# A change to a kernel

A Trainium2 kernel in raw Bass. Each change is traced through the code before it is run; then its result is given, and at the end why.

## The inputs

The reference program's inputs, by name, type and shape:

~~~text
L0_attn_x: float32 [8, 512, 128]
L0_attn_W1q: float32 [128, 128]
L0_attn_b1q: float32 [128]
L0_attn_W2q: float32 [128, 128]
L0_attn_b2q: float32 [128]
L0_attn_W1k: float32 [128, 128]
L0_attn_b1k: float32 [128]
L0_attn_W2k: float32 [128, 128]
L0_attn_b2k: float32 [128]
L0_attn_W1v: float32 [128, 128]
L0_attn_b1v: float32 [128]
L0_attn_W2v: float32 [128, 128]
L0_attn_b2v: float32 [128]
L0_attn_ln_w: float32 [128]
L0_attn_ln_b: float32 [128]
L0_ffn_w_gate: float32 [352, 128]
L0_ffn_w_up: float32 [352, 128]
L0_ffn_w_down: float32 [128, 352]
L1_attn_Wq: float32 [128, 1024]
L1_attn_bq: float32 [1024]
L1_attn_Wk: float32 [128, 64]
L1_attn_bk: float32 [64]
L1_attn_Wv: float32 [128, 64]
L1_attn_bv: float32 [64]
L1_attn_Wo: float32 [1024, 128]
L1_attn_bo: float32 [128]
L1_ffn_Wg: float32 [128, 8]
L1_ffn_bg: float32 [8]
L1_ffn_W1: float32 [8, 128, 512]
L1_ffn_b1: float32 [8, 512]
L1_ffn_W2: float32 [8, 512, 128]
L1_ffn_b2: float32 [8, 128]
~~~

## The kernel

This version passes the check below. Parts that the changes do not touch are left out, as marked.

~~~python
from contextlib import ExitStack
import numpy as np
import concourse.bass as bass
from concourse import mybir
F32 = mybir.dt.float32
F32R = mybir.dt.float32r
U32 = mybir.dt.uint32
ALU = mybir.AluOpType
ACT = mybir.ActivationFunctionType
X = mybir.AxisListType.X
P = 128
EPS = 1e-5
BLOCK = 16
# ... lines 14 to 27 stand in the diff
    def __init__(self, engine, semaphore):
        self.engine, self.semaphore, self.count = engine, semaphore, 0
    def __call__(self, instruction):
        instruction.then_inc(self.semaphore, 1)
        self.count += 1
        self.engine.wait_ge(self.semaphore, self.count)
class Step:
    def __init__(self, kind, r, k, g=None, t=None, m=None):
        self.kind, self.r, self.k, self.g, self.t, self.m = kind, r, k, g, t, m
def two_layers(nc, a, out):
    NB, S, D = a["L0_attn_x"].shape
    TT = S // P
    I0 = a["L0_ffn_w_gate"].shape[0]
    DK = a["L1_attn_Wk"].shape[1]
    H = a["L1_attn_Wq"].shape[1] // DK
    E = a["L1_ffn_Wg"].shape[1]
    HID = a["L1_ffn_W1"].shape[2]
    HC = HID // P
    IC = -(-I0 // P)
    IW = [min(P, I0 - P * c) for c in range(IC)]
    NBI, NBD = I0 // BLOCK, D // BLOCK
    SCALE0 = 1.0 / float(np.sqrt(np.float32(D * 256)))
    SCALE1 = 1.0 / float(np.sqrt(DK))
    assert (D, DK, TT, HC, E) == (P, 64, 4, 4, 8) and H % 4 == 0
# ... lines 52 to 54 left out
    SLOTS = E * ZONE + S
    ROW = P + 1
    LANDING = 1 + 2 * TOKENS + TILES * S
    ATT = H * TT
    LAG = 3
# ... lines 60 to 66 stand in the diff
    SMALL = 4
    OUTB = 2
    WT, XT, YT, YM = 4, 2, 2, 3
    INSERT = {15: 8, 19: 8, 23: 7}
    assert sum(INSERT.values()) == TILES
    FIRST_BEFORE = 45
    LAST_AFTER = ATT + 6
    DIRECT = 12
    INVERSE_AT = {DIRECT: 58, DIRECT + 1: 62, DIRECT + 2: 65, DIRECT + 3: 67}
    LAST_NORM_AT = {8: 60, 9: 61, 10: 63, 11: 64, 12: 64, 13: 65, 14: 66, 15: 67}
    LAST_WO_AT = [None, ATT + 1, ATT + 4]
    WO_AT = [ATT - 10, ATT + 21]
    BO_AT = ATT - 8
    NORM_AT = [TT * (GROUP * (o // GROUP) + 7 + (o % GROUP) // 2) + 1 + 2 * (o % 2) for o in range(H)]
    L0_AT = {1: -8, 2: -7, 3: -5, 4: -5, 5: -3, 6: -2, 7: -1, 8: -1, 9: 1, 10: 2, 13: 2, 14: 3, 15: 4, 16: 4,
             17: 8, 19: 16, 20: 17, 21: 24, 22: 25, 23: 32, 24: 33, 25: 38, 26: 39, 27: 41}
    L0_SLOTS = 29
    L0_DVE = [-14, -11, -11, -10, -7, -6, -4, -2, 0, 0, 9, 10, 13, 17, 18, 21, 25, 26, 29, 30, 30, 31, 32,
              33, 34, 37, 38, 39, 40, 42, 43, 44, 44]
    X_LOAD_AT = 45
    BEGIN_AT = {46: "xt", 48: "k", 50: "vg", 58: "rk"}
    GATE_EXP_AT = 51
    GATE_CUTS = [52, 53, 55, 56]
# ... lines 90 to 94 left out
    steps = [Step("pre", -1, k) for k in range(FIRST_BEFORE, ATT)]
    g_of, tile_at, count, tile = {}, {}, 0, 0
    for r in range(NB):
        for k in range(ATT):
            steps.append(Step("o", r, k, count))
            g_of[r, k] = count
            count += 1
            for _ in range(INSERT.get(k, 0) if r == NB - 1 else 0):
                tile_at[tile] = count // HC
                for m in range(HC):
                    steps.append(Step("ye", r, k, count, tile, m))
# ... lines 106 to 108 left out
    for k in range(ATT, LAST_AFTER):
        steps.append(Step("post", NB - 1, k, LAST + k - ATT))
    by_g = {st.g: st for st in steps if st.g is not None}
    group_of = {H * r + h: g_of[r, TT * h] // TT for r in range(NB) for h in range(H)}
# ... lines 113 to 116 left out
    def evacuated(st):
        if st.g is None or st.g % TT != 3:
# ... lines 119 to 121 left out
    def tile_events(st):
        if st.g is None or st.g % TT != 1:
# ... lines 124 to 126 left out
    def row_steps(st):
        if st.kind == "ye":
            return []
        return [(r, k) for r, k in ((st.r - 1, st.k + ATT), (st.r, st.k)) if 0 <= r and (k < ATT or r == NB - 1 or st.r > r)]
    def head_events(st):
        if st.kind not in ("pre", "o"):
            return []
        h, c = divmod(st.k, TT)
# ... lines 135 to 152 stand in the diff
        return LAST_WO_AT[part]
    def norm_at(r):
        at_ = dict(enumerate(NORM_AT))
        if r == NB - 1:
            at_ = {**at_, **LAST_NORM_AT}
        return at_
    def project_events(st):
        return [("wo", r, part) for r, k in row_steps(st) for part in range(3) if k == wo_at(r, part)]
    def l0_events(st):
        if st.kind not in ("pre", "o"):
            return []
        return [("l0", n, s) for n, k in ((st.r + 1, st.k), (st.r + 2, st.k - ATT)) if 0 < n < NB
                for s, at in L0_AT.items() if at == k]
    def begin_events(st):
        if st.kind not in ("pre", "o") or st.r + 1 >= NB or st.k not in BEGIN_AT:
# ... lines 168 to 176 left out
        }.get(s, [])
    TURN_WEIGHT = {3: 0, 5: 1, 9: 2}
    def weight_uses(s):
        return [("wt", TURN_WEIGHT[s], c) for c in range(IC)] if s in TURN_WEIGHT else []
    small_order = [u for s in range(L0_SLOTS) for u in l0_uses(0, s) + weight_uses(s)]
# ... lines 182 to 188 stand in the diff
    y_rows = nc.dram_tensor("y_rows", [LANDING, P], F32, kind="Internal").ap()
    w_rows = nc.dram_tensor("w_rows", [E, P, 4, HID], F32, kind="Internal").ap()
    scratch_s = nc.dram_tensor("sums_scratch", [GROUP, S], F32, kind="Internal").ap()
    scratch_r = nc.dram_tensor("inverse_scratch", [GROUP, S], F32, kind="Internal").ap()
    ctx = ExitStack()
    with ctx:
        def sb(name, shape, dt=F32):
# ... lines 196 to 202 stand in the diff
        w0 = sb("w0", [P, 6, P])
        wg0, wu0 = sb("wg0", [P, I0]), sb("wu0", [P, I0])
        wd0 = sb("wd0", [P, IC, P])
        b0 = sb("b0", [P, 5])
        b2v_row, lnw_row, lnb_row = sb("b2v_row", [P, P]), sb("lnw_row", [P, P]), sb("lnb_row", [P, P])
        bo_row = sb("bo_row", [P, P])
        bq, bk = sb("bq", [P, H]), sb("bk", [P, 1])
        bv_row, bg_row = sb("bv_row", [P, DK]), sb("bg_row", [P, E])
        ident, causal = sb("ident", [P, P]), sb("causal", [P, P])
        before, every = sb("before", [P, P]), sb("every", [P, P])
# ... lines 213 to 225 left out
        inv_d = over("inv_d", [P, H - DIRECT, S], 0)
# ... lines 227 to 229 left out
        q_hh, q_lm = sb("q_hh", [P, HEADS, S], F32R), sb("q_lm", [P, HEADS, S], F32R)
# ... lines 231 to 236 left out
        x_h, x_l = sb("x_h", [P, 2, S], F32R), sb("x_l", [P, 2, S], F32R)
# ... lines 238 to 245 left out
        raw = sb("raw", [P, RAW, S])
        on = sb("on", [P, H // 4, S])
# ... lines 248 to 277 left out
        split_h, split_l = sem("split_h"), sem("split_l")
# ... lines 279 to 281 left out
        small_full = [sem(f"small_full{i}") for i in range(SMALL)]
        small_free = [sem(f"small_free{i}") for i in range(SMALL)]
# ... lines 284 to 287 left out
        k_rounded, xh_done, qh_done = sem("k_rounded"), sem("xh_done"), sem("qh_done")
# ... lines 289 to 307 left out
        def copies(w):
            return [w[..., d, :] for d in range(2)]
# ... lines 310 to 314 left out
        def read_out(eng, name):
            i, n = ring.at(name)
            eng.wait_ge(small_free[i], n + 1)
        def filled(eng, name):
            i, n = ring.at(name)
            eng.wait_ge(small_full[i], n + 1)
            return ps_small[i], small_free[i]
# ... lines 322 to 328 left out
        def _(sp):
            def early(dst, src):
                sp.dma_start(dst, src).then_inc(w_l0, 16)
# ... lines 332 to 335 left out
            for n, (dst, src) in enumerate(((stage_gate, a["L0_ffn_w_gate"]), (stage_up, a["L0_ffn_w_up"]))):
                full = P * (IC - 1)
                sp.dma_start(dst[:, 0:full].rearrange("p (c k) -> p c k", c=IC - 1),
                             src[0:full, :].rearrange("(c p) k -> p c k", p=P)).then_inc(w_fp4[n], 16)
                sp.dma_start(dst[0:IW[-1], full:], src[full:, :]).then_inc(w_fp4[n], 16)
# ... lines 341 to 348 left out
            for n in range(2):
                sp.dma_start(raw[:, n, :], a["L1_attn_Wq"][:, n * 512:(n + 1) * 512]).then_inc(w_q[n], 16)
            def stage_expert(j):
# ... lines 352 to 354 left out
                src = a["L1_ffn_W2"][e].rearrange("(c p) f -> p c f", p=P) if second else a["L1_ffn_W1"][e]
                dst = stage[:, j % 4, :]
                sp.dma_start(dst.rearrange("p (c f) -> p c f", c=HC) if second else dst, src).then_inc(w_staged[j % 4], 16)
# ... lines 358 to 360 left out
            def store_m(gp_):
                read_out(sp, ("mt", gp_))
                at_ = (2 * gp_) % HEADS
# ... lines 364 to 369 left out
            def sums_and_inverses(r, k):
# ... lines 371 to 373 left out
                if c == 0 and 2 <= h <= GROUP * groups + 1:
# ... lines 375 to 378 left out
                    sp.dma_start(scratch_s[gh % GROUP][None, :], raw[DK:DK + 1, gh % RAW, :]).then_inc(sums_stored, 16)
# ... lines 380 to 384 left out
                four = r * (H // GROUP) + h // GROUP - 1
                if c == 1 and h >= 6 and h % GROUP == 2 and h // GROUP <= groups:
                    for i in range(2):
                        sp.wait_ge(inv_loaded[i], four * (GROUP // 2) * 16)
                    sp.wait_ge(inverted, four + 1)
                    sp.dma_start(scratch_r.rearrange("g (p n) -> (g p) n", p=P // GROUP), sums[:])\
                      .then_inc(inverse_stored, 16)
                    sp.wait_ge(inverse_stored, (four + 1) * 16)
# ... lines 393 to 435 left out
            for st in steps:
# ... lines 437 to 450 left out
                if st.kind in ("o", "ye") and st.r == NB - 1:
                    if st.kind == "o" and st.k == 0:
# ... lines 453 to 456 left out
                    if st.kind == "o" and st.k == 9:
                        for t in range(XT):
                            load_tile_rows(t)
                    here, c = divmod(st.g, TT)
# ... lines 461 to 468 left out
                    if st.kind == "o":
# ... lines 470 to 477 left out
        def _(pool):
# ... lines 479 to 502 left out
            for i in range(2):
                pool.memset(v_w[:, i, :, DK:], 1.0)
            pool.iota(tile_no[:], [[1, TILES]], 0, 0, allow_small_or_imprecise_dtypes=True).then_inc(consts, 1)
            pool.iota(zone_at[:], [[ZONE, E]], 0, 0, allow_small_or_imprecise_dtypes=True).then_inc(consts, 1)
            pool.iota(ahead[:, 0, :], [[ZONE, E]], 0, 0, allow_small_or_imprecise_dtypes=True).then_inc(consts, 1)
            pool.iota(spare[:], [[S, TILES], [1, TT]], 1 + 2 * TOKENS, TT, allow_small_or_imprecise_dtypes=True).then_inc(consts, 1)
            pool.memset(part_h[:].bitcast(F32), 0.0).then_inc(consts, 1)
            pool.wait_ge(split_h, 1)
            for hi, lo in zip(copies(wk_h), copies(wk_l)):
                pool.tensor_tensor(lo, stage_k, hi.bitcast(F32), ALU.subtract)
# ... lines 513 to 520 stand in the diff
                    pool.dma_start(x_rows[E * ZONE:, :].rearrange("(p i) c -> p (i c)", p=P), zeros).then_inc(zeroed[0], 16)
                for e in range(E):
                    pool.dma_start(x_rows[ZONE * e + S * n:ZONE * e + S * (n + 1), :].rearrange("(p i) c -> p (i c)", p=P),
                                   zeros).then_inc(zeroed[n % 2], 16)
            def scatter(n):
# ... lines 526 to 543 left out
            for j in range(2 * E):
                if SPLIT_STEPS[j] in (33, 48):
                    root()
                e, second = divmod(j, 2)
                pool.wait_ge(expert_h, j + 1)
                hi, lo = (w_t[:, e % WT, 2 * second + d, :] for d in range(2))
                pool.tensor_tensor(lo, stage[:, j % 4, :], hi.bitcast(F32), ALU.subtract).then_inc(expert_l, 1)
# ... lines 551 to 558 left out
            for t in range(TILES):
                read_out(pool, ("ty", t))
# ... lines 561 to 565 left out
        def _(act):
            def small(dst, src):
                act.dma_start(dst, src).then_inc(w_small, 16)
# ... lines 569 to 574 left out
            small(bq[:], a["L1_attn_bq"])
            small(bk[:], a["L1_attn_bk"])
            def drain(name, then):
                ps, free = filled(act, name)
                then(ps).then_inc(free, 1)
            def l0(n, s):
                if s == 2:
                    drain(("x0t", n), lambda ps: act.activation(x0t[:], ps[:], ACT.Identity))
                if s == 4:
                    for j, name in enumerate(("hq", "hk", "hv")):
                        drain((name, n), lambda ps: act.activation(hid0[:, j, :], ps[:], ACT.Gelu, bias=b0[:, j:j + 1]))
                if s == 6:
                    for j, name in enumerate(("qt", "kt")):
                        drain((name, n), lambda ps: act.activation(qk0[:, j, :], ps[:], ACT.Identity,
                                                                   bias=b0[:, 3 + j:4 + j]))
                if s == 8:
                    for j in range(TT - 1):
                        ps, _ = filled(act, ("s0", n, j))
                        act.activation(s0t[:, j, P * (j + 1):], ps[:, P * (j + 1):], ACT.Identity, scale=SCALE0)\
                           .then_inc(s0_spread, 1)
                if s == 10:
                    drain(("o0", n), lambda ps: act.activation(v0[:], ps[:].rearrange("p (i d) -> p i d", i=TT),
                                                               ACT.Identity))
                if s == 14:
                    drain(("xqt", n), lambda ps: act.activation(xqt[:], ps[:], ACT.Identity))
# ... lines 600 to 602 left out
                if s in (20, 22, 24, 26):
                    i = (s - 20) // 2
                    if i >= 2:
                        filled(act, ("dn", n, i - 2))
                    last = IW[-1]
                    def out_of(ps):
                        act.activation(hqt[:, i % 2, 0:IC - 1, :],
                                       ps[:, 0:(IC - 1) * P].rearrange("p (c t) -> p c t", c=IC - 1), ACT.Identity)
                        return act.activation(hqt[0:last, i % 2, IC - 1, :], ps[0:last, (IC - 1) * P:IC * P],
# ... lines 612 to 626 stand in the diff
                act.activation(mrow[:, pair % 2, :], ps[0:2 * TT, 0:P], ACT.Identity).then_inc(free, 1)
            def begin(use, n):
                if use == "xt":
                    ps, _ = filled(act, ("xt", n))
                    act.activation(x_h[:, n % 2, :], ps[:], ACT.Identity).then_inc(xh_done, 1)
                if use == "k":
                    ps, _ = filled(act, ("k", n))
                    act.activation(k_hl[:, n % 2, :], ps[:], ACT.Identity, bias=bk[:, 0:1])
                    act.activation(k_h1[0:DK, n % 2, :], ps[0:DK, :], ACT.Identity, bias=bk[0:DK, 0:1]).then_inc(k_rounded, 1)
            def turned_weight(n):
                for c in range(IC):
                    ps, free = filled(act, ("wt", n, c))
                    if n < 2:
                        w, src = (wg0, wu0)[n][:, P * c:P * c + IW[c]], ps[:, 0:IW[c]]
                    else:
                        w, src = wd0[0:IW[c], c, :], ps[0:IW[c], 0:P]
                    act.activation(w, src, ACT.Identity).then_inc(free, 1)
            def split_expert(j):
                e, second = divmod(j, 2)
# ... lines 646 to 648 left out
                act.activation(w_t[:, e % WT, 2 * second, :], stage[:, j % 4, :], ACT.Identity).then_inc(expert_h, 1)
            for s in range(L0_SLOTS):
# ... lines 651 to 654 left out
                    turned_weight(TURN_WEIGHT[s - 1])
                if s == 8:
                    act.wait_ge(w_small, N_SMALL * 16)
                    for wk in copies(wk_h):
                        act.activation(wk, stage_k, ACT.Identity)
# ... lines 660 to 667 stand in the diff
                    act.wait_ge(first_full, st.g + 1)
                    if st.g >= WIDE:
                        act.wait_ge(second_done, st.g - WIDE + 1)
                    ps = ps_first[st.g % 2][:]
                    if st.kind == "o":
                        act.activation(wide[:, st.g % WIDE, :], ps, ACT.Exp, scale=SCALE1).then_inc(wide_full, 1)
                    else:
                        if st.m == 0:
                            act.wait_ge(wt_loaded[st.t % WT], 48 * (st.t // WT + 1))
# ... lines 677 to 686 stand in the diff
                for use, n in begin_events(st):
                    begin(use, n)
                if st.kind in ("pre", "o") and st.k == GATE_EXP_AT and st.r + 1 < NB:
                    act.wait_ge(logits_ready, st.r + 2)
                    act.activation(gp[:], gp[:], ACT.Exp).then_inc(gate_exp, 1)
                i = evacuated(st)
                if i is not None and i in head_of:
# ... lines 694 to 696 left out
                    act.activation(raw[:, gh % RAW, :], ps_out[i % OUTB][:], ACT.Identity).then_inc(out_free[i % OUTB], 1)
                if st.kind == "o" and st.r == 0 and st.k in SPLIT_STEPS:
                    split_expert(SPLIT_STEPS.index(st.k))
        @block.vector
        def _(dve):
            link = Links(dve, dve_link)
            roots = [0]
            def fp4(src, dst, blocks, last, tags=(None, None, None)):
# ... lines 705 to 708 left out
                link(dve.tensor_reduce(peak, v(src), X, ALU.max, apply_absolute_value=True))
# ... lines 710 to 712 left out
                if tags[0] is not None:
                    yield tags[0]
                link(dve.tensor_tensor(v(t1[:, 0:n]), v(src), wide_(inverse), ALU.mult))
                link(dve.tensor_scalar(t2[:, 0:n].bitcast(U32), t1[:, 0:n].bitcast(U32), 0x7F800000, None,
                                       ALU.bitwise_and))
                if tags[1] is not None:
                    yield tags[1]
                link(dve.tensor_scalar(t2[:, 0:n], t2[:, 0:n], 1.0, 1.5 * 2.0 ** 22, ALU.max, ALU.mult))
                link(dve.tensor_tensor(t1[:, 0:n], t1[:, 0:n], t2[:, 0:n], ALU.add))
                link(dve.tensor_tensor(t1[:, 0:n], t1[:, 0:n], t2[:, 0:n], ALU.subtract))
                if tags[2] is not None:
                    yield tags[2]
                last(dve.tensor_tensor(v(dst), v(t1[:, 0:n]), wide_(scale), ALU.mult))
            def norm(dst, src, last, tag):
                for i in range(TT):
                    ins = dve.bn_stats(stats[:, i, :], src[:, i, :])
                link(ins)
                for i in range(TT):
                    ins = dve.bn_aggr(mv[:, i, :], stats[:, i, :])
                link(ins)
                yield tag
                var, root, half = rs[:, 0, :], rs[:, 1, :], rs[:, 2, :]
                dve.tensor_scalar(var, mv[:, :, 1], EPS, None, ALU.add).then_inc(var_set, 1)
# ... lines 736 to 738 left out
                link(dve.scalar_tensor_tensor(half, root, -0.5, root, ALU.mult, ALU.mult))
                link(dve.tensor_tensor(half, half, var, ALU.mult))
                link(dve.scalar_tensor_tensor(root, half, 1.5, root, ALU.add, ALU.mult))
                yield tag
                for i in range(TT):
                    ins = dve.tensor_scalar(dst[:, i, :], src[:, i, :], mv[:, i, 0:1], rs[:, 1, i:i + 1],
                                            ALU.subtract, ALU.mult)
                last(ins)
            def full(name):
                return filled(dve, name)
            def l0(n):
# ... lines 750 to 753 left out
                yield from norm(xn, xin, lambda ins: ins.then_inc(x0_done, 1), 0)
                yield 2
                dve.wait_ge(x0_done, n + 1)
                quantise = fp4(xn[:].rearrange("p i d -> p (i d)"), xq[:], TT * NBD,
                               lambda ins: ins.then_inc(xq_done, 1), (2, 4, 8))
# ... lines 759 to 762 left out
                ps, free = full(("v0", n))
                dve.tensor_tensor(v0[:], ps[:].rearrange("p (i d) -> p i d", i=TT), wide_(b2v_row), ALU.add)\
                   .then_inc(free, 1)
# ... lines 766 to 768 left out
                for j in range(TT):
                    ps, free = full(("s0", n, j))
                    if j < TT - 1:
                        dve.wait_ge(s0_spread, (TT - 1) * n + j + 1)
                    dve.scalar_tensor_tensor(s0t[:, j, P * j:P * j + P], ps[:, P * j:P * j + P],
                                             SCALE0, causal[:], ALU.mult, ALU.mult).then_inc(free, 1)
                yield last_product
                for _ in quantise:
                    pass
                def down(i):
                    ps, free = full(("dn", n, i))
                    x = xres[:, n, i, :] if i == TT - 1 else xin[:, i, :]
                    dve.tensor_tensor(x, x, ps[:, 0:P], ALU.add).then_inc(free, 1)
                def attended(tag):
                    yield tag
                    read_out(dve, ("o0", n))
# ... lines 785 to 787 left out
                for i in range(TT):
                    s = 18 + 2 * i
                    yield s
                    if i == 0:
                        read_out(dve, ("g0", n, TT - 1))
                    if i >= 2:
                        down(i - 2)
                    ps, free = full(("u0", n, i))
                    dve.tensor_tensor(sg[:, i, :], sg[:, i, :], ps[:, 0:I0], ALU.mult).then_inc(free, 1)
                    read_out(dve, ("u0", n, i))
                    yield from fp4(sg[:, i, :], sg[:, i, :], NBI, lambda ins: ins.then_inc(hq_done, 1), (s, s, None))
# ... lines 799 to 802 left out
                link(dve.tensor_tensor(v0[:], v0[:], wide_(lnb_row), ALU.add))
# ... lines 804 to 806 left out
                read_out(dve, ("dn", n, TT - 2))
                link(dve.tensor_tensor(xres[:, n, :, :], xin[:], v0[:], ALU.add))
                yield 28
                down(TT - 1)
                read_out(dve, ("dn", n, TT - 1))
                if n:
# ... lines 813 to 825 stand in the diff
                dve.tensor_reduce(mneg[:, (gh // 2) % 2, col:col + 1], ps[:], X, ALU.max, negate=True)\
                   .then_inc(free, 1)
            over_e = lambda t: t.unsqueeze(2).to_broadcast([P, TT, E])
            def begin(use, n):
                i = n % 2
                if use == "xt":
                    dve.wait_ge(xh_done, n + 1)
                    ps, free = full(("xt", n))
                    dve.tensor_tensor(x_l[:, i, :], ps[:], x_h[:, i, :].bitcast(F32), ALU.subtract).then_inc(free, 1)
                if use == "k":
                    dve.wait_ge(k_rounded, n + 1)
                    ps, free = full(("k", n))
                    dve.scalar_tensor_tensor(k_hl[DK:, i, :], ps[DK:, :], bk[DK:, 0:1],
                                             k_hl[DK:, i, :].bitcast(F32), ALU.add, ALU.subtract).then_inc(free, 1)
                if use == "vg":
                    ps, free = full(("vg", n))
                    both = ps[:, 0:TT * (DK + E)].rearrange("p (i d) -> p i d", i=TT)
                    dve.tensor_tensor(v_w[:, i, :, 0:DK], both[:, :, 0:DK],
                                      bv_row[:].unsqueeze(1).to_broadcast([P, TT, DK]), ALU.add)
                    dve.tensor_tensor(gp[:], both[:, :, DK:], bg_row[:].unsqueeze(1).to_broadcast([P, TT, E]), ALU.add)\
                       .then_inc(free, 1)
                    read_out(dve, ("vg", n))
                    link(dve.tensor_reduce(gs[:, 0, :], gp[:], X, ALU.max))
                    dve.tensor_tensor(gp[:], gp[:], over_e(gs[:, 0, :]), ALU.subtract).then_inc(logits_ready, 1)
            def gates(n):
                dve.wait_ge(gate_exp, n + 1)
                link(dve.tensor_reduce(gs[:, 1, :], gp[:], X, ALU.add))
# ... lines 853 to 855 left out
                for i in range(TT):
# ... lines 857 to 859 left out
                    last = dve.tensor_tensor(geq[:, E * i:E * i + E, :], other, this, ALU.is_equal)
                link(last)
# ... lines 862 to 865 left out
                link(dve.tensor_tensor(gcmp[:], gcmp[:], geq[:], ALU.add))
                chosen = picked_t[:].rearrange("p i e -> p (i e)")
                link(dve.tensor_reduce(chosen, gcmp[:], X, ALU.add))
# ... lines 869 to 872 left out
                link(dve.tensor_reduce(gs[:, 3, :], gsel[:], X, ALU.add))
                link(dve.tensor_scalar(gs[:, 3, :], gs[:, 3, :], 1e-8, None, ALU.add))
                link(dve.reciprocal(gs[:, 3, :], gs[:, 3, :]))
                link(dve.tensor_tensor(gsel[:], gsel[:], over_e(gs[:, 3, :]), ALU.mult))
            def slots(n):
                ps, free = full(("rk", n))
                for i in range(TT):
                    at_ = n * TT + i
                    link(dve.tensor_tensor(ahead[:, at_ + 1, :], ahead[:, at_, :],
                                           ps[:, TT * E + E * i:TT * E + E * i + E], ALU.add))
                dve.tensor_tensor(slot[:], ahead[:, n * TT:n * TT + TT, :],
                                  ps[:, 0:TT * E].rearrange("p (i e) -> p i e", i=TT), ALU.add).then_inc(free, 1)
# ... lines 885 to 896 left out
                for b in range(2):
                    last = dve.tensor_tensor(geqs[:, b], slot[:], over_e(slot_f[:, b, :]), ALU.is_equal)
                link(last)
                for b in range(2):
                    last = dve.tensor_tensor(geqs[:, b], geqs[:, b], gsel[:], ALU.mult)
                link(last)
                for b in range(2):
                    last = dve.tensor_reduce(gate[:, n, b, :], geqs[:, b], X, ALU.add)
                link(last)
            def table():
                nt, half = tb_nt[:, 0, :], tb_nt[:, 1, :]
# ... lines 908 to 930 left out
            def tile_in(t):
                i = t % 2
                ps, free = full(("tx", t))
                dve.tensor_copy(xt_h[:, i, :], ps[:]).then_inc(tile_hi, 1)
                dve.wait_ge(tile_hi, t + 1)
                dve.tensor_tensor(xt_l[:, i, :], ps[:], xt_h[:, i, :].bitcast(F32), ALU.subtract).then_inc(free, 1)
# ... lines 937 to 940 left out
                dve.tensor_tensor(to_u[:, t % WT, :], to_f[:], target, ALU.add).then_inc(to_set, 1)
            def tile_turned(t):
                ps, free = full(("ty", t))
                if t >= YM:
                    landed(dve, t - YM)
                dve.tensor_copy(y_m[:, t % YM, :, :], ps[:].rearrange("p (i d) -> p i d", i=TT)).then_inc(free, 1)
# ... lines 947 to 959 left out
            def combine(n, b):
# ... lines 961 to 965 left out
                for i in range(TT):
                    last = dve.scalar_tensor_tensor(xres[:, n, i, :], yab[:, n, i, b, :], gate[:, n, b, i:i + 1],
                                                    xres[:, n, i, :], ALU.mult, ALU.add)
                if b == 0:
                    keep(last)
                elif n < NB - 1:
                    last.then_inc(out_ready, 1)
                else:
                    keep(last)
            def row_end(r, k):
                for half in range(3):
                    if wo_at(r, half) is not None and k == wo_at(r, half) + 1:
                        ps, free = full(("wo", r, half))
                        if half == 2:
                            read_out(dve, ("wo", r, 1))
                        elif half or r == NB - 1:
                            kept()
                        ins = dve.tensor_tensor(xres[:, r, :, :], xres[:, r, :, :],
                                                ps[:].rearrange("p (i d) -> p i d", i=TT), ALU.add)
                        ins.then_inc(free, 1)
                if k == BO_AT:
                    read_out(dve, ("wo", r, 0))
                    keep(dve.tensor_tensor(xres[:, r, :, :], xres[:, r, :, :],
                                           bo_row[:].unsqueeze(1).to_broadcast([P, TT, P]), ALU.add))
                h, c = divmod(k, TT)
                if c == 0 and h >= 6 and h % GROUP == 2 and h // GROUP <= (H if r < NB - 1 else DIRECT) // GROUP:
                    four = r * (H // GROUP) + h // GROUP - 1
                    dve.wait_ge(sums_loaded, (four + 1) * 16)
                    dve.reciprocal(sums[:], sums[:]).then_inc(inverted, 1)
                if r == NB - 1:
                    for o, at_ in INVERSE_AT.items():
                        if k == at_:
                            gh = H * r + o
                            emptied(dve, group_of[gh])
                            dve.reciprocal(inv_d[0:DK, o - DIRECT, :], raw[DK:, gh % RAW, :]).then_inc(inverted_d, 1)
                for o, at_ in norm_at(r).items():
                    if k == at_:
                        gh = H * r + o
                        if r == NB - 1 and o >= DIRECT:
                            dve.wait_ge(inverted_d, o - DIRECT + 1)
                            inverse = inv_d[0:DK, o - DIRECT, :]
                        else:
                            dve.wait_ge(inv_loaded[gh % 2], (gh // 2 + 1) * 16)
                            inverse = inv[0:DK, gh % 2, :]
                        if o == H // 2:
                            filled(dve, ("wo", r, 0))
                        dve.tensor_tensor(on[DK * (o % 2):DK * (o % 2) + DK, (o // 2) % (H // 4), :],
                                          raw[0:DK, gh % RAW, :], inverse, ALU.mult).then_inc(normed, 1)
            for i in range(2):
                link(dve.memset(k_h1[DK:DK + 1, i, :].bitcast(F32), 1.0))
            cuts = l0(0)
            tag = next(cuts)
            for s in range(L0_SLOTS):
                while tag == s:
                    tag = next(cuts, None)
                for n in {0: (0, 1), 8: (2,)}.get(s, ()):
                    src, blocks = fp4_stages[n]
                    dve.wait_ge(w_fp4[n], (2, 2, 1)[n] * 16)
                    for _ in fp4(src, src, blocks, lambda ins: ins.then_inc(wq_done, 1)):
                        pass
            cuts = {n: l0(n) for n in range(1, NB)}
            for n in range(1, NB):
                next(cuts[n])
# ... lines 1029 to 1040 stand in the diff
                for event, t in tile_events(st):
                    (tile_in if event == "tx" else tile_turned)(t)
                if st.kind == "ye":
                    y = y_of(st)
                    dve.wait_ge(wide_full, st.g + 1)
                    dve.tensor_tensor(part_l[:, y % PARTS, :], wide[:, st.g % WIDE, :],
                                      part_h[:, y % PARTS, :].bitcast(F32), ALU.subtract).then_inc(lo_done, 1)
                i = evacuated(st)
                if i is not None and i in tile_of:
# ... lines 1050 to 1054 left out
                if st.kind in ("pre", "o") and st.r + 1 < NB:
# ... lines 1056 to 1059 left out
                    if st.r + 1 == NB - 1:
                        for _ in range(TABLE_CUTS.count(st.k)):
                            next(table_cuts, None)
                if st.kind == "o" and st.r == NB - 1:
# ... lines 1064 to 1068 left out
        def _(pe):
            def into(name, fill):
                i, n = ring.at(name)
                if n:
                    pe.wait_ge(small_free[i], n)
                fill(ps_small[i]).then_inc(small_full[i], 1)
            def three(ps, a_h, a_l, b_h, b_l, start=True, stop=True):
                pe.matmul(ps, a_h, b_h, start=start, stop=False)
                pe.matmul(ps, a_h, b_l, start=False, stop=False)
                return pe.matmul(ps, a_l, b_h, start=False, stop=stop)
            def turn(ps, tiles):
                for i in range(TT):
                    last = pe.transpose(ps[:, P * i:P * i + P], tiles(i), ident[:])
                return last
            def l0(n, s):
                if s == 1:
                    pe.wait_ge(x0_done, n + 1)
                    into(("x0t", n), lambda ps: turn(ps, lambda i: xn[:, i, :]))
                if s == 3:
                    read_out(pe, ("x0t", n))
                    for j, name in enumerate(("hq", "hk", "hv")):
                        into((name, n), lambda ps: pe.matmul(ps[:], w0[:, j, :], x0t[:], start=True, stop=True))
                if s == 5:
                    for j, name in enumerate(("qt", "kt")):
                        read_out(pe, (("hq", "hk")[j], n))
                        into((name, n), lambda ps: pe.matmul(ps[:], w0[:, 3 + j, :], hid0[:, j, :],
                                                             start=True, stop=True))
                    read_out(pe, ("hv", n))
                    def values(ps):
                        for i in range(TT):
                            last = pe.matmul(ps[:, P * i:P * i + P], hid0[:, 2, P * i:P * i + P], w0[:, 5, :],
                                             start=True, stop=True)
                        return last
                    into(("v0", n), values)
                if s == 7:
                    read_out(pe, ("kt", n))
                    for j in range(TT):
                        into(("s0", n, j), lambda ps: pe.matmul(ps[:, P * j:], qk0[:, 1, P * j:P * j + P],
                                                                qk0[:, 0, P * j:], start=True, stop=True))
                if s == 9:
                    read_out(pe, ("s0", n, TT - 1))
                    def attend(ps):
                        for i in range(TT):
                            for j in range(i + 1):
                                last = pe.matmul(ps[:, P * i:P * i + P], s0t[:, j, P * i:P * i + P], v0[:, j, :],
                                                 start=(j == 0), stop=(j == i))
                        return last
                    into(("o0", n), attend)
                if s == 13:
                    pe.wait_ge(xq_done, n + 1)
                    into(("xqt", n), lambda ps: turn(ps, lambda i: xq[:, P * i:P * i + P]))
                if s == 15:
                    read_out(pe, ("xqt", n))
                    for i in range(TT):
                        into(("g0", n, i), lambda ps: pe.matmul(ps[:, 0:I0], xqt[:, P * i:P * i + P], wg0[:],
                                                                start=True, stop=True))
                if s in (21, 23, 25, 27):
                    i = (s - 21) // 2
                    read_out(pe, ("ht", n, i))
                    def down(ps):
                        for c in range(IC):
                            last = pe.matmul(ps[:, 0:P], hqt[0:IW[c], i % 2, c, :], wd0[0:IW[c], c, :],
                                             start=(c == 0), stop=(c == IC - 1))
                        return last
                    into(("dn", n, i), down)
                if s in (17, 19, 21, 23):
                    i = (s - 17) // 2
                    into(("u0", n, i), lambda ps: pe.matmul(ps[:, 0:I0], xqt[:, P * i:P * i + P], wu0[:],
                                                            start=True, stop=True))
                if s in (19, 21, 23, 25):
                    i = (s - 19) // 2
                    pe.wait_ge(hq_done, n * TT + i + 1)
                    def turn_h(ps):
                        for c in range(IC):
                            last = pe.transpose(ps[0:IW[c], P * c:P * c + P], sg[:, i, P * c:P * c + IW[c]], ident[:])
                        return last
# ... lines 1145 to 1155 stand in the diff
                    read_out(pe, ("k", n))
                pe.wait_ge(qh_done, gh + 1)
                into(("mx", gh, j), lambda ps: pe.matmul(ps[:], q_hh[:, gh % HEADS, P * j:P * j + P], k_hl[:, n % 2, :],
                                                         start=True, stop=True))
            def turn_maxima(pair):
                read_out(pe, ("mx", 2 * pair + 1, TT - 1))
                into(("mt", pair), lambda ps: pe.transpose(ps[0:2 * TT, 0:P], mneg[:, pair % 2, :], ident[:]))
            def by_token(n, w_h, w_l, cols):
                def fill(ps):
                    for i in range(TT):
                        t = slice(P * i, P * i + P)
                        last = three(ps[:, cols * i:cols * i + cols], x_h[:, n % 2, t], x_l[:, n % 2, t], w_h[:], w_l[:])
                    return last
                return fill
            def begin(use, n):
                if use == "xt":
                    pe.wait_ge(x1_done, n + 1)
                    into(("xt", n), lambda ps: turn(ps, lambda i: xr[:, i, 0:P]))
                if use == "k":
                    read_out(pe, ("xt", n))
                    into(("k", n), lambda ps: three(ps[:], twice(wk_h[:]), twice(wk_l[:]), x_h[:, n % 2, :], x_l[:, n % 2, :]))
                if use == "vg":
                    into(("vg", n), by_token(n, wvg_h, wvg_l, DK + E))
                if use == "rk":
# ... lines 1180 to 1184 left out
                    into(("rk", n), counts)
            def first(st):
                if st.g:
                    pe.wait_ge(wide_full, st.g - 1)
                ps = ps_first[st.g % 2][:]
                if st.kind == "o":
# ... lines 1191 to 1197 stand in the diff
                    last = pe.matmul(ps, k_h1[0:DK + 1, n, t], q_lm[0:DK + 1, gh % HEADS, :], start=False, stop=True)
                else:
                    if st.m == 0:
                        read_out(pe, ("tx", st.t))
                        pe.wait_ge(wt_loaded[st.t % WT], 48 * (st.t // WT + 1))
                    hid = slice(P * st.m, P * st.m + P)
                    last = three(ps, w_t[:, st.t % WT, 0, hid], w_t[:, st.t % WT, 1, hid],
                                 xt_h[:, st.t % 2, :], xt_l[:, st.t % 2, :])
                last.then_inc(first_full, 1)
            def second(st):
                i, c = divmod(st.g, TT)
# ... lines 1209 to 1211 left out
                if st.kind == "o":
                    if st.k == 0:
                        read_out(pe, ("vg", st.r))
                    pe.wait_ge(wide_full, st.g + 1)
                    last = pe.matmul(ps_out[b][:], v_w[:, st.r % 2, c, :], wide[:, st.g % WIDE, :],
                                     start=(c == 0), stop=(c == TT - 1))
                else:
                    y = y_of(st)
                    pe.wait_ge(lo_done, y + 1)
                    f = slice(P * c, P * c + P)
                    last = three(ps_out[b][:], w_t[:, st.t % WT, 2, f], w_t[:, st.t % WT, 3, f],
                                 part_h[:, y % PARTS, :], part_l[:, y % PARTS, :], start=(c == 0), stop=(c == TT - 1))
                last.then_inc(second_done, 1)
            def project(r, part):
                tiles = (slice(0, 4), slice(4, 8 if r < NB - 1 else 6), slice(6, 8))[part]
                pe.wait_ge(normed, H * r + 2 * tiles.stop)
                def fill(ps):
                    for i in range(TT):
                        for g in range(tiles.start, tiles.stop):
                            last = pe.matmul(ps[:, P * i:P * i + P], on[:, g % (H // 4), P * i:P * i + P], wo[:, g, :],
                                             start=(g == tiles.start), stop=(g == tiles.stop - 1))
                    return last
                into(("wo", r, part), fill)
            def tile_rows(t):
                pe.wait_ge(xm_loaded[t % XT], 16 * (t // XT + 1))
                into(("tx", t), lambda ps: turn(ps, lambda i: x_m[:, t % XT, i, 0:P]))
            def tile_turn(t):
                emptied(pe, tile_at[t])
                into(("ty", t), lambda ps: turn(ps, lambda i: y_t[:, t % YT, P * i:P * i + P]))
            def turn_weight(n):
                src = fp4_stages[n][0]
                pe.wait_ge(wq_done, n + 1)
                for c in range(IC):
                    if n < 2:
                        into(("wt", n, c), lambda ps: pe.transpose(ps[:, 0:IW[c]], src[0:IW[c], P * c:P * c + P],
                                                                   ident[0:IW[c], 0:IW[c]]))
                    else:
                        into(("wt", n, c), lambda ps: pe.transpose(ps[0:IW[c], 0:P], src[:, P * c:P * c + IW[c]],
# ... lines 1250 to 1258 left out
            pe.wait_ge(split_l, 2)
# ... lines 1260 to 1280 left out
def kernel(**inputs):
# ... lines 1282 to 1286 left out
    bq = laid["L1_attn_bq"].reshape(16, 64).T
# ... lines 1288 to 1302 left out
~~~

## The check

Each version is built for the chip and then run in the instruction-level simulator with its race detector on. The run must end, and the outputs must be finite and agree with the reference within bounds. A version can fail by a data race, a semaphore race, a deadlock, NaN or inf, wrong values, a read of memory that it has not written, or a refusal by the build. The simulator fills memory that was never written with NaN and refuses most reads of bytes that still belong to an earlier tile.

## Change 1, to the kernel above

~~~diff
--- before.py
+++ after.py
@@ -14,14 +14,12 @@
 FP4_MAX = 6.0
 MAGIC = 1.5 * 2.0 ** 23
 class Ring:
-    def __init__(self, banks, order, kind):
-        self.total, self.place, n = [0] * banks, {}, 0
-        for name in order:
+    def __init__(self, banks, order):
+        self.total, self.place = [0] * banks, {}
+        for n, name in enumerate(order):
             assert name not in self.place, name
-            i = banks - 1 if name[0] == kind else n % (banks - 1)
-            n += name[0] != kind
-            self.place[name] = (i, self.total[i])
-            self.total[i] += 1
+            self.place[name] = (n % banks, self.total[n % banks])
+            self.total[n % banks] += 1
     def at(self, name):
         return self.place[name]
 class Links:
@@ -60,7 +58,6 @@
     WIDE = 4
     PARTS = 4
     HEADS = 6
-    QUERY_AT = 1
     LEAD = 3
     RAW = 6
     GROUP = 4
@@ -135,18 +132,16 @@
         gh, events = H * st.r + h, []
         if 0 <= gh + LEAD < H * NB:
             events.append(("mx", gh + LEAD, c))
-        if c == QUERY_AT and h % 2 == 0 and 0 <= gh + LEAD + 1 < H * NB:
-            events.append(("q", (gh + LEAD + 1) // 2))
         if c == 1 and h % 2 == 1 and 0 <= gh + 1 < H * NB:
             events.append(("mt", (gh + 1) // 2))
+        if c == 2 and 0 <= gh + LEAD + 1 < H * NB:
+            events.append(("q", gh + LEAD + 1))
         return events
-    def split_heads(st, after):
-        if st.kind not in ("pre", "o"):
+    def split_head(st):
+        if st.kind not in ("pre", "o") or st.k % TT != 3:
             return None
-        at_ = TT * (H * st.r) + st.k - QUERY_AT - after
-        pair, b = divmod(at_, 2 * TT)
-        gh = 2 * pair + LEAD + 1 + b
-        return gh if b < 2 and 0 <= gh < H * NB else None
+        gh = H * st.r + st.k // TT + LEAD + 1
+        return gh if 0 <= gh < H * NB else None
     def wo_at(r, part):
         if part == 0 or r < NB - 1:
             return WO_AT[part] if part < 2 else None
@@ -182,7 +177,7 @@
     for st in steps:
         small_order += head_events(st) + tile_events(st) + project_events(st)
         small_order += [u for _, n, s in l0_events(st) for u in l0_uses(n, s)] + begin_events(st)
-    ring = Ring(SMALL, small_order, "q")
+    ring = Ring(SMALL, small_order)
     def bank_of(i):
         return i % OUTB, i // OUTB
     x_rows = nc.dram_tensor("x_rows", [SLOTS, ROW], F32, kind="Internal").ap()
@@ -196,7 +191,7 @@
             return ctx.enter_context(nc.sbuf_tensor(name, shape, dt))
         def sem(name):
             return ctx.enter_context(nc.semaphore(name))
-        wq_h, wq_l = sb("wq_h", [P, H // 2, P], F32R), sb("wq_l", [P, H // 2, P], F32R)
+        wq_h, wq_l = sb("wq_h", [P, H, 2, DK], F32R), sb("wq_l", [P, H, 2, DK], F32R)
         wk_h, wk_l = sb("wk_h", [P, 2, DK], F32R), sb("wk_l", [P, 2, DK], F32R)
         wvg_h, wvg_l = sb("wvg_h", [P, DK + E], F32R), sb("wvg_l", [P, DK + E], F32R)
         wo = sb("wo", [P, H // 2, P])
@@ -513,8 +508,10 @@
             pool.tensor_tensor(wvg_l[:], stage_vg, wvg_h[:].bitcast(F32), ALU.subtract)
             for n in range(2):
                 pool.wait_ge(split_h, n + 2)
-                src, four = raw[:, n, :].rearrange("p (h d) -> p h d", d=P), slice(4 * n, 4 * n + 4)
-                pool.tensor_tensor(wq_l[:, four, :], src, wq_h[:, four, :].bitcast(F32), ALU.subtract).then_inc(split_l, 1)
+                src = raw[:, n, :].rearrange("p (h d) -> p h d", d=DK)
+                for hi, lo in zip(copies(wq_h[:, 8 * n:8 * n + 8]), copies(wq_l[:, 8 * n:8 * n + 8])):
+                    ins = pool.tensor_tensor(lo, src, hi.bitcast(F32), ALU.subtract)
+                ins.then_inc(split_l, 1)
             def zero(n):
                 if n == 0:
                     pool.wait_ge(consts, N_CONSTS)
@@ -612,15 +609,12 @@
                                               ACT.Identity)
                     drain(("ht", n, i), out_of)
             def round_q(gh):
-                ps, _ = filled(act, ("q", gh // 2))
+                ps, _ = filled(act, ("q", gh))
                 if gh >= HEADS:
                     r, h = divmod(gh - HEADS, H)
                     act.wait_ge(first_full, g_of[r, TT * h + TT - 1] + 1)
-                rows = slice(DK * (gh % 2), DK * (gh % 2) + DK)
-                for half in range(2):
-                    last = act.activation(q_hh[DK * half:DK * half + DK, gh % HEADS, :], ps[rows, :], ACT.Identity,
-                                          bias=bq[rows, gh % H:gh % H + 1])
-                last.then_inc(qh_done, 1)
+                act.activation(q_hh[:, gh % HEADS, :], ps[:], ACT.Identity, bias=bq[:, gh % H:gh % H + 1])\
+                   .then_inc(qh_done, 1)
             def copy_m(pair):
                 ps, free = filled(act, ("mt", pair))
                 act.wait_ge(m_loaded[pair % 2], pair // 2 * 16)
@@ -660,8 +654,10 @@
                     act.activation(wvg_h[:], stage_vg, ACT.Identity).then_inc(split_h, 1)
                     for n in range(2):
                         act.wait_ge(w_q[n], 16)
-                        act.activation(wq_h[:, 4 * n:4 * n + 4, :], raw[:, n, :].rearrange("p (h d) -> p h d", d=P),
-                                       ACT.Identity).then_inc(split_h, 1)
+                        src = raw[:, n, :].rearrange("p (h d) -> p h d", d=DK)
+                        for hi in copies(wq_h[:, 8 * n:8 * n + 8]):
+                            last = act.activation(hi, src, ACT.Identity)
+                        last.then_inc(split_h, 1)
             act.wait_ge(split_l, 2)
             for st in steps:
                 if st.kind in ("o", "ye"):
@@ -677,10 +673,10 @@
                         for dst in (part_h[:, y_of(st) % PARTS, :], wide[:, st.g % WIDE, :]):
                             ins = act.activation(dst, ps, ACT.Gelu_apprx_tanh, bias=b_t[:, st.t % WT, st.m:st.m + 1])
                         ins.then_inc(wide_full, 1)
-                if split_heads(st, 1) is not None:
-                    round_q(split_heads(st, 1))
                 for event in head_events(st):
-                    if event[0] == "mt":
+                    if event[0] == "q":
+                        round_q(event[1])
+                    elif event[0] == "mt":
                         copy_m(event[1])
                 for _, n, s in l0_events(st):
                     l0(n, s)
@@ -813,13 +809,11 @@
                     dve.wait_ge(scattered, 2 * TT * n * 16)
                 yield from norm(xr[:, :, 0:P], xres[:, n, :, :], lambda ins: ins.then_inc(x1_done, 1), 28)
             def lo_q(gh):
-                rows, h, i = slice(DK * (gh % 2), DK * (gh % 2) + DK), gh % H, gh % HEADS
+                h, i = gh % H, gh % HEADS
                 dve.wait_ge(qh_done, gh + 1)
-                ps, free = full(("q", gh // 2))
-                ins = dve.scalar_tensor_tensor(q_lm[0:DK, i, :], ps[rows, :], bq[rows, h:h + 1],
-                                               q_hh[rows, i, :].bitcast(F32), ALU.add, ALU.subtract)
-                if gh % 2:
-                    ins.then_inc(free, 1)
+                ps, free = full(("q", gh))
+                dve.scalar_tensor_tensor(q_lm[0:DK, i, :], ps[0:DK, :], bq[0:DK, h:h + 1],
+                                         q_hh[0:DK, i, :].bitcast(F32), ALU.add, ALU.subtract).then_inc(free, 1)
             def maximum(gh, j):
                 ps, free = full(("mx", gh, j))
                 col = TT * (gh % 2) + j
@@ -1029,12 +1023,12 @@
             gate_cuts, slot_cuts = {n: gates(n) for n in range(NB)}, {n: slots(n) for n in range(NB)}
             table_cuts = table()
             for st in steps:
-                if split_heads(st, 2) is not None:
-                    lo_q(split_heads(st, 2))
                 if st.kind in ("pre", "o"):
                     for n, k in ((st.r + 1, st.k), (st.r + 2, st.k - ATT)):
                         for _ in range(L0_DVE.count(k) if 0 < n < NB else 0):
                             next(cuts[n], None)
+                if split_head(st) is not None:
+                    lo_q(split_head(st))
                 for event in head_events(st):
                     if event[0] == "mx":
                         maximum(event[1], event[2])
@@ -1145,11 +1139,12 @@
                     into(("ht", n, i), turn_h)
             def twice(w):
                 return w.rearrange("p t d -> p (t d)")
-            def query(pair):
-                n, i = divmod(pair, H // 2)
-                if i == 0:
+            def query(gh):
+                n, h = divmod(gh, H)
+                if h == 0:
                     read_out(pe, ("xt", n))
-                into(("q", pair), lambda ps: three(ps[:], wq_h[:, i, :], wq_l[:, i, :], x_h[:, n % 2, :], x_l[:, n % 2, :]))
+                into(("q", gh), lambda ps: three(ps[:], twice(wq_h[:, h]), twice(wq_l[:, h]),
+                                                 x_h[:, n % 2, :], x_l[:, n % 2, :]))
             def scores_for_maximum(gh, j):
                 n = gh // H
                 if gh % H == 0 and j == 0:
@@ -1191,7 +1186,7 @@
                     h, c = divmod(st.k, TT)
                     gh, n = H * st.r + h, st.r % 2
                     if c == 0:
-                        read_out(pe, ("q", gh // 2))
+                        read_out(pe, ("q", gh))
                         pe.wait_ge(m_loaded[(gh // 2) % 2], (gh // 4 + 1) * 16)
                     t = slice(P * c, P * c + P)
                     pe.matmul(ps, k_hl[:, n, t], q_hh[:, gh % HEADS, :], start=True, stop=False)
~~~

### Trace

1. Hunks in order.
 - `Ring`: the reserved bank for `"q"` goes; entry n sits in bank `n % 4`, SMALL = 4, counted by `small_full`/`small_free`.
 - `QUERY_AT` goes.
 - `head_events`: one `("q", gh)` per head at c == 2, appended after `mx` and `mt`; `split_head` gives a head at c == 3.
 - `wq_h`, `wq_l`: [P, 8, 128] becomes [P, 16, 2, 64].
 - Pool and ACT splits of Wq use `copies`, signalling `split_l` and `split_h`.
 - `round_q`: one activation over 128 partitions into `q_hh`. ACT runs it from its event loop.
 - `lo_q`: partitions 0..63, one `free` increment per head, moved after the L0 cuts.
 - PE `query` per head with `twice`; `first` reads out `("q", gh)`.

2. Shapes. `wq_h[:, 8:16]` is [P, 8, 2, 64] and `copies` gives two [P, 8, 64] views. `raw[:, n, :]` has 512 columns, so "p (h d)" with d = 64 gives [P, 8, 64]. Head 8n+j takes columns 64j..64j+63, as before (pair i used columns 128i..128i+127). `twice(wq_h[:, h])` is [P, 2, 64] turned into [P, 128], one contiguous run, so the stationary operand is 128x128 and the output is 128x512 fp32, one 2 KiB bank. `twice` is defined just above `query`, and `copies` before the engine blocks. Legal.

3. Semaphores of the split. ACT raises `split_h` to 1 after wvg, then once per n on the second copy; Pool waits n + 2, that is 2 and 3. Could the first copy be unfinished at that count? The ACT queue is strict FIFO by the Trainium skill's PSUM page, and both halves precede the increment. On Pool, each core does its own share in order, so the second subtract completing on all cores covers the first. `split_l` reaches 1 and 2; ACT and PE wait for 2. `raw` is overwritten by ACT only after `act.wait_ge(split_l, 2)`. Closed.

4. Values. With weights doubled, PSUM partitions 0..63 and 64..127 both hold q of head gh. `q_hh` was the rounded q in both halves and is so again. The bias is `bq[:, gh % H]`; the old code read column h at partitions 0..63 for even heads and 64..127 for odd ones. Does each column hold the head's bias in both halves? `reshape(16, 64).T` has 64 rows and the tile has 128; the lines completing it are left out. The printed lines show nothing that zeroes one half, and `bk` is used over both halves in the same fashion. `lo_q` computes ps + bq - q_hh on partitions 0..63, which is the low part. `k_hl` holds high and low halves of k against `q_hh`, unchanged.

5. Event counts. First q: r = -1, h = 12, k = 50, gh + 4 = 0. `xt` of row 0 is filled at k = 46 and `query(0)` reads it out for h == 0. Its score, `mx` of head 0, comes at k = 52 and waits `qh_done >= 1`. `split_head` at k = 51 gives -16 + 12 + 4 = 0, so `lo_q(0)` follows. Middle: row 0, h = 5: q 9 at k = 22, lo at k = 23. Last: row NB-1, h = 11 gives q 16·NB - 1 at k = 46, lo at 47; h = 12 gives 16·NB and both are skipped. "ye" steps make neither. Every q has one round, one lo, one free.

6. WAR on `q_hh` and `q_lm`. Round of gh waits for the last `first` of gh - 6; when run, the current head is gh - 4, so that step is long issued. `first` of gh - 6 itself read out its q, so DVE's reads of the old `q_hh` are done. `lo_q` waits `qh_done`, inheriting the same order for `q_lm`. The scores of gh - 6 are earlier on PE. Closed.

7. PSUM sharing between readers. ACT reads the q bank, then raises `qh_done`; DVE waits for it before reading, so the two never meet in the bank. PE refills only after `small_free`. Mixed freeing by ACT and DVE on one bank is ordered, because a refill waits for the previous free. No collision.

8. Ring deadlock: non-q entries. Old reuse distance was 3 non-q entries. Two q entries are at least five apart, so a window of four holds at most one q; each non-q whose fourth entry back is not a q now waits on the entry three or four non-q back, never tighter than before.

9. Ring deadlock: the q entry. Let E, a, b, c precede q. New q waits for E to be freed; in the old ring c, issued earlier, already waited for E. No new demand from E.

10. Ring deadlock: what waits on q. The fourth entry after q needs `lo_q`, which DVE reaches one step later.
 - k = 50: q, vg, mx51, mx52, mx53: the free is due at DVE step 51.
 - k = 38: q, dn, ht, mx39, mx40: due at step 39; the DVE cut at 39 comes first, but dn and ht were issued at 38.
 - k = 2: q, xqt, mx3, mx4, g0: fine.
 - k = 58: q, rk, mx59, hq, hk: hk at PE step 59 needs DVE's `lo_q` in step 59. No L0_DVE entry is -5, so nothing precedes it there; it needs ACT's round of step 58. hv already needed mx59 freed later in the same DVE step.
 The c == 3 cuts are only at 31, 39 and 43. For 31: q30, mx31, mx32, dn, u0, so PE meets q's bank at step 32, after the cut's step. No cycle appears in the printed lines.

11. Does a looser ring expose a hazard that bank reuse had closed? `wg0`, `wu0`, `wd0` are written by ACT before it drains `xqt`, which PE reads out before g0. `v0` precedes the s0 reads on DVE, closed by `read_out(("s0", n, 3))`. `mneg` of pair p + 2 is written after a later `mx` is full, and MATMULs complete in program order, so transpose p is done. `hqt` waits on dn i - 2. All explicit.

12. Space. Two tensors grow from 4 to 8 KiB per partition, 8 KiB in all. Several allocations are left out, so the total cannot be formed; this remains the open risk against about 208 KiB.

13. Weighing. The riskiest new access is PE's refill of a q bank while ACT and DVE may still read it; `lo_q` waits `qh_done` and alone frees it, and `into` waits for that free. No fault is found; the forecast is a pass, with space and unseen dispatch lines as residue.

Verdict before the run: it passes the check (chance of passing: 84 in 100).

### Result

The version deadlocked.

~~~text
DeadlockException: Deadlock detected!
simulate(): machine quiescent with 35 timeline(s) still parked — deadlock:
  core 0 I-104: parked on SemWait { wait: SyncWait { sync_type: semaphore, id: 129, ant_name: Some("small_free3"), wait_mode: sem_ge_imm, wait_value: Some(21), wait_reg: None }, receive_overhead_ns: 0 }
  core 0 I-11318: parked on SemWait { wait: SyncWait { sync_type: semaphore, id: 126, ant_name: Some("small_free0"), wait_mode: sem_ge_imm, wait_value: Some(16), wait_reg: None }, receive_overhead_ns: 29 }
  core 0 I-2286: parked on SemWait { wait: SyncWait { sync_type: semaphore, id: 116, ant_name: Some("expert_h"), wait_mode: sem_ge_imm, wait_value: Some(1), wait_reg: None }, receive_overhead_ns: 35 }
[cut]
~~~

## Trying a fix

The printed part, cut after three lines, likely shows SP in `store_m` at `small_free3` >= 21, PE in `into` at `small_free0` >= 16, and Pool at `expert_h` >= 1. If the left-out prologue holds 38 entries (IC = 3), entry 64 is `("q", 3)` and its bank's last holder, entry 60, is `("qt", 1)`. At r = -1, k = 62, PE waits for `qt` to be freed. ACT frees it in `l0(1, 6)`, in that same step (L0_AT -2), but the new `round_q(event[1])` in the `head_events` loop comes first and waits for `("q", 3)`: a cycle. Trace step 9 missed this order. The rounding can follow that step's `l0` drains; deferring it to c == 3, ahead of the `l0` drains there, would likely also do, but delays `qh_done`. DVE's `lo_q` already follows its cuts.

~~~diff
--- before.py
+++ after.py
@@ -675,10 +675,11 @@
                         ins.then_inc(wide_full, 1)
                 for event in head_events(st):
-                    if event[0] == "q":
-                        round_q(event[1])
-                    elif event[0] == "mt":
+                    if event[0] == "mt":
                         copy_m(event[1])
                 for _, n, s in l0_events(st):
                     l0(n, s)
+                for event in head_events(st):
+                    if event[0] == "q":
+                        round_q(event[1])
                 for use, n in begin_events(st):
                     begin(use, n)
~~~

At k = 62 ACT now drains `qt` and `kt`, both filled from step 61, before it waits for q 3, so PE can refill the bank. The only other ACT drain of a c == 2 step in `L0_AT` is `o0` at k = 2, filled at k = 1. No count changes, and `qh_done` still precedes `lo_q` at c == 3. The remaining risk is a second cycle through left-out DVE cuts or PE's event order, or a bias layout not printed. Chance of passing: 85 in 100.

The patched version passed the check.

The run confirms that rounding after the `l0` drains removes the deadlock, and that no second fault was behind it in the simulator; the patched version was not run on a chip. The patch cures the fault: it moves one call within a step and keeps every part of the change. The prologue's 38 entries and the engines of the parked waits remain guesses at left-out lines, and the c == 3 placement was not run.

## Why change 1 failed

A consumer's wait for a new ring entry must come after every instruction of its own queue that the filling engine still needs to reach and fill that entry. This follows from the code's order; the Trainium skill's PSUM page adds that ScalarE is strict FIFO. Before the change ACT rounded no query at 62: `split_heads(st, 1)` gave heads 2 and 3 at 58 and 59, before `qt` entered the ring at 61. The private bank alone would not have saved the new order, because PE would have met the old `mx` at 62, which also needs `qt` freed, before the query. A chip would hang too (not run).

The trace in hindsight. Step 9 went wrong: "No new demand from E." It correctly saw that c already waited for E in the old ring; at 62 that is the old `mx` waiting for `qt` in a ring of three banks. It did not check what ACT awaits before freeing E. That old `mx` put no ACT wait ahead of the drain; the new `q` does.

Step 10 examined only frees that depend on q's own bank, at 50, 38, 2, 58 and 30. It never visited 62, where `5: -3, 6: -2` puts `qt` in the ring at 61 and its drain at 62. Writing the seven names of steps 61 and 62 beside ACT's loop order shows the cycle.

Step 10's list for `k` = 50 holds for the later rows that begin another row; in the "pre" steps there is no `mx51`, since with `LEAD` = 3 the first maximum is at `k` = 52. Its closing claim, "No cycle appears in the printed lines", is false: the cycle at 62 stands in them. Step 8 compares reuse distances soundly but says nothing of ACT's new wait.

To carry over. When a consumer waits for an entry of an in-order ring, list every free that the filling engine waits for up to and including that entry. None of them may need, directly or through other engines, an instruction that stands after the wait on the consumer's own queue, within a step as well as across steps.
